# A change to a kernel

A Trainium2 kernel in Tile for eight cores. Each change is traced through the code before it is run; then its result is given, and at the end why.

## The reference

~~~python
import numpy as np
import jax
import jax.numpy as jnp
def _softmax(x, axis=-1):
    return jax.nn.softmax(x, axis=axis)
def _gelu(x):
    return jax.nn.gelu(x, approximate=True)
def _silu(x):
    return jax.nn.silu(x)
def _sigmoid(x):
    return jax.nn.sigmoid(x)
def _layernorm(x, axis=-1, eps=1e-05):
    m = jnp.mean(x, axis=axis, keepdims=True)
    v = jnp.var(x, axis=axis, keepdims=True)
    return (x - m) / jnp.sqrt(v + eps)
def _scatter_add(tgt, idx, src, axis=0):
    return tgt.at[idx].add(src)
def _segment_sum(src, seg, n):
    return jax.ops.segment_sum(src, seg, n)
kernel_name = 'mk_sandwich_d1_jaxref_r4_ffcc90'
def setup_float32(seed: int=0):
    np.random.seed(seed)
    _w = jnp.asarray
    def _L0_attn_setup():
        import jax, jax.numpy as jnp
        import numpy as np
        DIM = 512
        N_HEADS = 32
        N_KV_HEADS = 8
        HEAD_DIM = 64
        REPEATS = N_HEADS // N_KV_HEADS
        SLIDING_WINDOW = 256
        EPS = 1e-06
        B, T = (2, 512)
        def _alibi_slopes(n):
            r = 2.0 ** (-8.0 / n)
            return jnp.asarray([r ** i for i in range(n)], dtype=jnp.float32)
        def _rms_norm(x, w, eps):
            var = jnp.mean(x * x, axis=-1, keepdims=True)
            return x * jax.lax.rsqrt(var + eps) * w
        key = jax.random.key(0)
        ks = jax.random.split(key, 6)
        s = 0.02
        return {'x': jax.random.normal(ks[0], (B, T, DIM), jnp.float32), 'wq': jax.random.normal(ks[1], (N_HEADS * HEAD_DIM, DIM), jnp.float32) * s, 'wk': jax.random.normal(ks[2], (N_KV_HEADS * HEAD_DIM, DIM), jnp.float32) * s, 'wv': jax.random.normal(ks[3], (N_KV_HEADS * HEAD_DIM, DIM), jnp.float32) * s, 'wo': jax.random.normal(ks[4], (DIM, N_HEADS * HEAD_DIM), jnp.float32) * s, 'q_norm_w': jnp.ones((N_HEADS * HEAD_DIM,), jnp.float32), 'k_norm_w': jnp.ones((N_KV_HEADS * HEAD_DIM,), jnp.float32)}
    _L0_attn_in = _L0_attn_setup()
    def _L0_ffn_setup():
        import jax, jax.numpy as jnp
        import numpy as np
        HIDDEN = 512
        INTER = 1408
        B, S = (2, 512)
        def _ternary(key, shape):
            return jax.random.randint(key, shape, -1, 2).astype(jnp.float32)
        key = jax.random.key(0)
        ks = jax.random.split(key, 7)
        x = jax.random.normal(ks[0], (B, S, HIDDEN), dtype=jnp.float32)
        gate_w = _ternary(ks[1], (INTER, HIDDEN))
        up_w = _ternary(ks[2], (INTER, HIDDEN))
        down_w = _ternary(ks[3], (HIDDEN, INTER))
        gate_s = jax.random.uniform(ks[4], (INTER,), minval=0.01, maxval=0.1, dtype=jnp.float32)
        up_s = jax.random.uniform(ks[5], (INTER,), minval=0.01, maxval=0.1, dtype=jnp.float32)
        down_s = jax.random.uniform(ks[6], (HIDDEN,), minval=0.01, maxval=0.1, dtype=jnp.float32)
        return {'x': x, 'gate_w': gate_w, 'up_w': up_w, 'down_w': down_w, 'gate_s': gate_s, 'up_s': up_s, 'down_s': down_s}
    _L0_ffn_in = _L0_ffn_setup()
    _d = {'L0_attn_x': _L0_attn_in['x'], 'L0_attn_wq': _L0_attn_in['wq'], 'L0_attn_wk': _L0_attn_in['wk'], 'L0_attn_wv': _L0_attn_in['wv'], 'L0_attn_wo': _L0_attn_in['wo'], 'L0_attn_q_norm_w': _L0_attn_in['q_norm_w'], 'L0_attn_k_norm_w': _L0_attn_in['k_norm_w'], 'L0_ffn_gate_w': _L0_ffn_in['gate_w'], 'L0_ffn_up_w': _L0_ffn_in['up_w'], 'L0_ffn_down_w': _L0_ffn_in['down_w'], 'L0_ffn_gate_s': _L0_ffn_in['gate_s'], 'L0_ffn_up_s': _L0_ffn_in['up_s'], 'L0_ffn_down_s': _L0_ffn_in['down_s']}
    _x0 = _d['L0_attn_x']
    _d['L0_attn_x'] = jax.random.normal(jax.random.fold_in(jax.random.key(0), 1), (4, 512, 512), dtype=_x0.dtype)
    del _x0
    return _d
def reference_float32(L0_attn_x, L0_attn_wq, L0_attn_wk, L0_attn_wv, L0_attn_wo, L0_attn_q_norm_w, L0_attn_k_norm_w, L0_ffn_gate_w, L0_ffn_up_w, L0_ffn_down_w, L0_ffn_gate_s, L0_ffn_up_s, L0_ffn_down_s):
    def _L0_attn_ref(x, wq, wk, wv, wo, q_norm_w, k_norm_w):
        import jax, jax.numpy as jnp
        import numpy as np
        DIM = 512
        N_HEADS = 32
        N_KV_HEADS = 8
        HEAD_DIM = 64
        REPEATS = N_HEADS // N_KV_HEADS
        SLIDING_WINDOW = 256
        EPS = 1e-06
        B, T = (2, 512)
        def _alibi_slopes(n):
            r = 2.0 ** (-8.0 / n)
            return jnp.asarray([r ** i for i in range(n)], dtype=jnp.float32)
        def _rms_norm(x, w, eps):
            var = jnp.mean(x * x, axis=-1, keepdims=True)
            return x * jax.lax.rsqrt(var + eps) * w
        bsz, seqlen, _ = x.shape
        xq = _rms_norm(x @ wq.T, q_norm_w, EPS)
        xk = _rms_norm(x @ wk.T, k_norm_w, EPS)
        xv = x @ wv.T
        xq = xq.reshape(bsz, seqlen, N_HEADS, HEAD_DIM).transpose(0, 2, 1, 3)
        xk = xk.reshape(bsz, seqlen, N_KV_HEADS, HEAD_DIM).transpose(0, 2, 1, 3)
        xv = xv.reshape(bsz, seqlen, N_KV_HEADS, HEAD_DIM).transpose(0, 2, 1, 3)
        xk = jnp.repeat(xk, REPEATS, axis=1)
        xv = jnp.repeat(xv, REPEATS, axis=1)
        pos = jnp.arange(seqlen)
        dist = pos[None, :] - pos[:, None]
        slopes = _alibi_slopes(N_HEADS)
        alibi = slopes[:, None, None] * dist.astype(jnp.float32)
        allowed = (dist <= 0) & (dist >= -SLIDING_WINDOW)
        bias = jnp.where(allowed[None], alibi, -jnp.inf)
        scale = 1.0 / jnp.sqrt(jnp.asarray(HEAD_DIM, jnp.float32))
        scores = jnp.einsum('bhtd,bhsd->bhts', xq, xk) * scale + bias[None]
        attn = jax.nn.softmax(scores, axis=-1)
        out = jnp.einsum('bhts,bhsd->bhtd', attn, xv)
        out = out.transpose(0, 2, 1, 3).reshape(bsz, seqlen, N_HEADS * HEAD_DIM)
        return out @ wo.T
    def _L0_ffn_ref(x, gate_w, up_w, down_w, gate_s, up_s, down_s):
        import jax, jax.numpy as jnp
        import numpy as np
        HIDDEN = 512
        INTER = 1408
        B, S = (2, 512)
        def _ternary(key, shape):
            return jax.random.randint(key, shape, -1, 2).astype(jnp.float32)
        b, s, h = x.shape
        xf = x.reshape(b * s, h)
        g = jnp.einsum('th,ih->ti', xf, gate_w) * gate_s
        u = jnp.einsum('th,ih->ti', xf, up_w) * up_s
        hdn = jax.nn.silu(g) * u
        out = jnp.einsum('ti,hi->th', hdn, down_w) * down_s
        return out.reshape(b, s, -1)
    x = L0_attn_x
    x = x + _layernorm(_L0_attn_ref(_layernorm(x, axis=-1), L0_attn_wq, L0_attn_wk, L0_attn_wv, L0_attn_wo, L0_attn_q_norm_w, L0_attn_k_norm_w), axis=-1)
    x = x + _layernorm(_L0_ffn_ref(_layernorm(x, axis=-1), L0_ffn_gate_w, L0_ffn_up_w, L0_ffn_down_w, L0_ffn_gate_s, L0_ffn_up_s, L0_ffn_down_s), axis=-1)
    return x
_drawn_inputs = setup_float32
def setup_float32(seed=0):
    import zlib
    import numpy as np
    out = dict(_drawn_inputs(seed))
    spreads = {'L0_attn_q_norm_w': (1.0, 0.2), 'L0_attn_k_norm_w': (1.0, 0.2)}
    factors = {}
    for name, (base, spread) in spreads.items():
        noise = np.random.default_rng([zlib.crc32(name.encode()), seed]).standard_normal(out[name].shape)
        drawn = base * np.exp(spread * noise) if base else spread * noise
        out[name] = jnp.asarray(drawn.astype(out[name].dtype))
    for name, factor in factors.items():
        out[name] = (out[name] * factor).astype(out[name].dtype)
    return out
def setup_inputs():
    return {k: jnp.asarray(v).astype(jnp.bfloat16) for k, v in setup_float32(0).items()}
def reference(**inputs):
    out = reference_float32(**{k: v.astype(jnp.float32) for k, v in inputs.items()})
    return jax.tree.map(lambda v: v.astype(jnp.bfloat16), out)
~~~

## The kernel

This version passes the check below.

~~~python
import numpy as np
import concourse.bass as bass
import concourse.tile as tile
from concourse import mybir
from concourse.kernels.custom_comms.operand import get_peer_info
from concourse.libnrt import ArmIdentity
from concourse.masks import make_identity
BF = mybir.dt.bfloat16
F32 = mybir.dt.float32
ALU = mybir.AluOpType
ACT = mybir.ActivationFunctionType
ENG = mybir.EngineType
AX = mybir.AxisListType
GROUPS = [list(range(8))]
JS = ("core_a", "core_b")
ALL = ("core_a", "core_b", "hbm")
NH = 32
ND = 4
NV = NH - ND
VC = 66
LOW, HIGH, HIGH_SUM = float(np.exp(-42.0)), float(np.exp(30.0)), float(np.exp(32.0))
def decay_tables():
    s = np.arange(128)[:, None, None]
    off = np.array([0, 128, 256])[None, :, None]
    slope = (2.0 ** (-0.25 * np.arange(ND, NH)))[None, None, :]
    return np.exp(slope * (s - off - 64.0)).astype(np.float32)
def input_shard_spec():
    return {
        "L0_attn_x": (JS, None, None),
        "L0_attn_wq": (JS, "hbm"),
        "L0_attn_wk": (JS, "hbm"),
        "L0_attn_wv": (JS, "hbm"),
        "L0_attn_wo": ("hbm", JS),
        "L0_ffn_gate_w": (ALL, None),
        "L0_ffn_up_w": (ALL, None),
        "L0_ffn_gate_s": (ALL,),
        "L0_ffn_up_s": (ALL,),
        "L0_ffn_down_w": (ALL, None),
        "L0_ffn_down_s": (ALL,),
    }
class Serial:
    def __init__(self, nc, sem):
        self.sem, self.count, self.last = sem, 0, None
        self.vector, self.scalar, self.gpsimd, self.tensor = (
            SerialEngine(self, e) for e in (nc.vector, nc.scalar, nc.gpsimd, nc.tensor))
class SerialEngine:
    def __init__(self, serial, engine):
        self.serial, self.engine = serial, engine
    def __getattr__(self, name):
        op, s, e = getattr(self.engine, name), self.serial, self.engine
        def issue(*args, **kw):
            if s.count and not (s.last == name == "matmul"):
                e.wait_ge(s.sem, s.count)
            op(*args, **kw).then_inc(s.sem, 1)
            s.count += 1
            s.last = name
        return issue
class Scratch:
    def __init__(self, tiles):
        self.tiles, self.turn = tiles, {}
    def tile(self, shape, dtype, name, tag=None, bufs=1):
        ring = self.tiles[tag or name]
        n = self.turn[tag or name] = self.turn.get(tag or name, -1) + 1
        return ring[n % len(ring)]
def kernel(tc, ins, outs):
    with (
        tc.sbuf_pool(name="const", bufs=1) as cp,
        tc.sbuf_pool(name="work", bufs=4) as wp,
        tc.psum_pool(name="ps", bufs=4) as pp,
        tc.manual_schedule(),
    ):
        body(tc, ins, outs, cp, wp, pp)
def body(tc, ins, outs, cp, wp, pp):
    nc = tc.nc
    out = outs[0]
    X = ins["L0_attn_x"]
    par = nc.sync.partition_id() % 2
    def bank(dtype=F32, cols=512, tag="s"):
        return pp.tile([128, cols], dtype, name="ps" + tag, tag=tag, bufs=4 if tag == "s" else 2)
    ident = cp.tile([128, 128], BF, name="ident")
    make_identity(nc, ident[:])
    ones = cp.tile([128, 128], BF, name="ones")
    nc.vector.memset(ones[:], 1.0)
    junk_in = cp.tile([128, 512], BF, name="junk_in", tag="junk")
    nc.vector.memset(junk_in[:], 0.0)
    mhalf = cp.tile([128, 4], F32, name="mhalf")
    nc.vector.memset(mhalf[:], -0.5)
    blk = cp.tile([128, 2], BF, name="blk")
    nc.vector.memset(blk[:], 0.0)
    for h in range(2):
        nc.vector.memset(blk[64 * h:64 * h + 64, h:h + 1], 1.0)
    wk_n = cp.tile([128, 256], BF, name="wk_n")
    nc.scalar.dma_start(out=wk_n[:], in_=ins["L0_attn_wk"][:, :])
    xs = cp.tile([128, 4, 512], BF, name="xs")
    nc.sync.dma_start(
        out=xs[:, 0:2, :],
        in_=X[0, bass.ds((1 - par) * 128, 256), :].rearrange("(t p) d -> p t d", p=128))
    nc.sync.dma_start(out=xs[:, 2, :], in_=X[0, bass.ds((3 - par) * 128, 128), :])
    nc.sync.dma_start(out=xs[:, 3, :], in_=X[0, bass.ds(par * 128, 128), :])
    wq_n = cp.tile([128, 4, 256], BF, name="wq_n")
    wq_v = ins["L0_attn_wq"].rearrange("(h r d) m -> h d r m", h=2, r=4)
    for h in range(2):
        nc.scalar.dma_start(out=wq_n[64 * h:64 * h + 64], in_=wq_v[h])
    wv_n = cp.tile([128, 256], BF, name="wv_n")
    nc.scalar.dma_start(out=wv_n[:], in_=ins["L0_attn_wv"][:, :])
    ftab = nc.inline_tensor(decay_tables(), name="decays")
    fac = cp.tile([128, 3, NV], F32, name="fac")
    nc.sync.dma_start(out=fac[:], in_=ftab[:, :, :])
    warm = cp.tile([128, 1], F32, name="warm")
    nc.scalar.activation(warm[:], mhalf[:, 0:1], ACT.Exp)
    qn = cp.tile([32, 2, 64], BF, name="qn")
    kn = cp.tile([8, 2, 64], BF, name="kn")
    nc.sync.dma_start(
        out=qn[:], in_=ins["L0_attn_q_norm_w"].rearrange("(h o d) -> h o d", o=1, d=64)
        .to_broadcast([32, 2, 64]))
    nc.sync.dma_start(
        out=kn[:], in_=ins["L0_attn_k_norm_w"].rearrange("(h o d) -> h o d", o=1, d=64)
        .to_broadcast([8, 2, 64]))
    table = nc.inline_tensor(
        np.stack([np.zeros((128, 1)), np.ones((128, 1))]).astype(np.float32), name="parity")
    flag = cp.tile([128, 1], F32, name="flag")
    wo_n = cp.tile([128, 2, 512], BF, name="wo_n")
    gun = [cp.tile([88, 2, 512], BF, name=f"{nm}n") for nm in ("gate", "up")]
    sbc = [cp.tile([128, 176], BF, name=f"{nm}c") for nm in ("gate", "up")]
    dn = cp.tile([64, 1408], BF, name="dn", tag="dn")
    dc = cp.tile([128, 64], BF, name="dc")
    def late_loads(after):
        first = nc.sync.dma_start(
            out=wo_n[:], in_=ins["L0_attn_wo"].rearrange("(t p) c -> p t c", p=128))
        tc.add_manual_dep(
            first.ins, after.ins.name,
            mybir.DependencyInfo(mybir.DependencyClass.Sync, mybir.DependencyReason.DATA),
            reason="loads behind the gather")
        nc.sync.dma_start(
            out=flag[:], in_=table[bass.ds(par, 1), :, :].rearrange("a p o -> (a p) o"))
        for i, nm in enumerate(("gate", "up")):
            nc.sync.dma_start(
                out=gun[i][:], in_=ins[f"L0_ffn_{nm}_w"].rearrange("(t p) d -> p t d", t=2))
            nc.sync.dma_start(
                out=sbc[i][:],
                in_=ins[f"L0_ffn_{nm}_s"].rearrange("(o p) -> o p", o=1).to_broadcast([128, 176]))
        nc.sync.dma_start(out=dn[:], in_=ins["L0_ffn_down_w"][:, :])
        nc.sync.dma_start(
            out=dc[:], in_=ins["L0_ffn_down_s"].rearrange("(o p) -> o p", o=1).to_broadcast([128, 64]))
    sk = cp.tile([128, 256], BF, name="sk")
    sq = cp.tile([128, 1024], BF, name="sq")
    sv = cp.tile([128, 256], BF, name="sv")
    so = cp.tile([128, 1024], BF, name="so")
    sgu = cp.tile([128, 8, 176], BF, name="sgu")
    sd = cp.tile([128, 704], BF, name="sd")
    gk = cp.tile([128, 8, 256], BF, name="gk", tag="gk")
    gq = cp.tile([128, 8, 1024], BF, name="gq", tag="gq")
    gv = cp.tile([128, 8, 256], BF, name="gv", tag="gv")
    go = cp.tile([128, 8, 1024], BF, name="go")
    ggu = cp.tile([128, 8, 8, 176], BF, name="ggu")
    gd = cp.tile([128, 8, 704], BF, name="gd")
    st1 = cp.tile([128, 4, 6], F32, name="st1")
    mv1 = cp.tile([128, 4, 2], F32, name="mv1")
    sm1 = cp.tile([128, 1], F32, name="sm1")
    nm1 = cp.tile([128, 4], F32, name="nm1")
    hT = cp.tile([128, 4, 512], BF, name="hT")
    rs1 = cp.tile([128, 4], F32, name="rs1")
    ev1 = cp.tile([128, 4], F32, name="ev1")
    kraw = cp.tile([128, 4, 512], BF, name="kraw", tag="D")
    kT = cp.tile([128, 4, 512], BF, name="kT")
    ksq = cp.tile([128, 4, 512], BF, name="ksq", tag="C")
    rk = cp.tile([128, 4], F32, name="rk")
    V = [cp.tile([128, 8, VC], BF, name=f"V{i}") for i in range(5)]
    for i in range(4):
        nc.gpsimd.memset(V[i][:, :, 64:VC], 1.0)
    dist = cp.tile([128, 3, 128], F32, name="dist")
    nc.gpsimd.iota(dist[:], [[128, 3], [1, 128]], base=0, channel_multiplier=-1,
                   allow_small_or_imprecise_dtypes=True)
    nc.gpsimd.affine_select(out=dist[:], in_=dist[:], pattern=[[128, 3], [1, 128]], base=0,
                            channel_multiplier=-1, compare_op=ALU.is_ge, fill=1.0e6)
    nc.gpsimd.affine_select(out=dist[:], in_=dist[:], pattern=[[-128, 3], [-1, 128]], base=256,
                            channel_multiplier=1, compare_op=ALU.is_ge, fill=1.0e6)
    dec = cp.tile([128, 3, ND, 128], BF, name="dec")
    frep = cp.tile([128, 3, NV, VC], BF, name="frep", tag="frep")
    nc.gpsimd.memset(frep[:, :, :, 65:VC], 1.0)
    rcs = cp.tile([128, 2, 8, 4, 2], F32, name="rcs")
    acc = cp.tile([128, 8], F32, name="acc")
    wcol = cp.tile([128, 4, 4], F32, name="wcol")
    knt = cp.tile([128, 8], F32, name="knt")
    pieces = [(gk, sk), (gq, sq), (gv, sv), (go, so), (ggu, sgu), (gd, sd)]
    with tc.collective(
        replica_groups=GROUPS, shared_outs=[g[:] for g, _ in pieces], sems=len(pieces)
    ) as cc:
        def gather(n):
            g, src = pieces[n]
            cc.remote_dma_broadcast_einops(
                g[:], src[:], remote_sem=cc.sems[n],
                repeat="R p k f -> S p k R f" if g is ggu else "R p f -> S p R f")
            cc.wait_inc(cc.sems[n], 16, acquire=[g[:]])
        def transposes(blocks, tag="s"):
            pt = bank(BF, 1024, tag=tag)
            for o, src in blocks:
                p, n = src.shape[0], src.shape[1]
                nc.tensor.transpose(pt[0:n, o:o + p], src, ident[0:p, 0:p])
            return pt
        def spread_factors(u, q):
            sl = slice(7 * q, 7 * q + 7)
            nc.gpsimd.tensor_copy(frep[:, u, sl, 0:65], fac[:, u, sl].unsqueeze(2).to_broadcast([128, 7, 65]))
        pt = transposes([(128 * k, wk_n[:, 128 * k:128 * k + 128]) for k in range(2)])
        nc.vector.tensor_copy(sk[:], pt[:, 0:256])
        gather(0)
        for k in range(2):
            pt = transposes([(128 * r, wq_n[:, r, 128 * k:128 * k + 128]) for r in range(4)])
            if k == 0:
                nc.vector.tensor_copy(sq[:, 0:512], pt[:, 0:512])
            else:
                nc.scalar.copy(sq[:, 512:1024], pt[:, 0:512])
        gather(1)
        svp = transposes([(128 * k, wv_n[:, 128 * k:128 * k + 128]) for k in range(2)], tag="f")
        for q in range(4):
            spread_factors(0, q)
        hn = [wp.tile([128, 512], BF, name="hn", bufs=4) for _ in range(4)]
        def bn(i):
            nc.vector.bn_stats(st1[:, i, :], xs[:, i, :])
        def ag(i):
            nc.vector.bn_aggr(mv1[:, i, :], st1[:, i, :])
        def neg(i):
            nc.vector.tensor_scalar(nm1[:, i:i + 1], mv1[:, i, 0:1], -1.0, None, op0=ALU.mult)
        def centre(i):
            nc.scalar.activation(hn[i][:], xs[:, i, :], ACT.Identity, bias=nm1[:, i:i + 1])
        def flip(i):
            pt = transposes([(128 * k, hn[i][:, 128 * k:128 * k + 128]) for k in range(4)])
            nc.vector.tensor_copy(hT[:, :, 128 * i:128 * i + 128],
                                  pt[:, 0:512].rearrange("p (k t) -> p k t", k=4))
        junk = bank(tag="O")
        def heat(n):
            for _ in range(n):
                nc.tensor.matmul(junk[:], lhsT=ones[:], rhs=junk_in[:], start=True, stop=True)
        heat(5)
        bn(0)
        bn(1)
        ag(0)
        neg(0)
        bn(2)
        ag(1)
        neg(1)
        ag(2)
        nc.scalar.activation(hn[3][:], xs[:, 3, :], ACT.Copy, accum_out=sm1[:])
        centre(0)
        nc.vector.tensor_scalar(hn[2][:], xs[:, 2, :], mv1[:, 2, 0:1], None, op0=ALU.subtract)
        nc.vector.tensor_scalar(nm1[:, 3:4], sm1[:], 1.0 / 512, None, op0=ALU.mult)
        nc.vector.tensor_scalar(hn[3][:], xs[:, 3, :], nm1[:, 3:4], None, op0=ALU.subtract)
        centre(1)
        flip(0)
        heat(1)
        flip(2)
        flip(3)
        flip(1)
        late_loads(nc.scalar.copy(sv[:], svp[:, 0:256]))
        gather(2)
        bn(3)
        ag(3)
        nc.vector.tensor_scalar(rs1[:], mv1[:, :, 1], 1e-5, None, op0=ALU.add)
        nc.vector.tensor_scalar(ev1[:], rs1[:], 1e-6, None, op0=ALU.mult)
        for q in range(4):
            spread_factors(1, q)
        nc.gpsimd.tensor_tensor(rs1[:], rs1[:], mhalf[:], op=ALU.pow)
        for j in range(4):
            ps = bank()
            for kt in range(4):
                nc.tensor.matmul(
                    ps[:], lhsT=gk[:, 2 * j + kt // 2, 128 * (kt % 2):128 * (kt % 2) + 128],
                    rhs=hT[:, kt, :], start=kt == 0, stop=kt == 3)
            nc.scalar.activation(ksq[:, j, :], ps[:], ACT.Square)
            nc.scalar.activation(dec[:, 0:3, j, :], dist[:], ACT.Exp, scale=-(2.0 ** (-0.25 * j)))
            nc.vector.tensor_copy(kraw[:, j, :], ps[:])
        def rsqrt(dst, scale, eps):
            nc.vector.scalar_tensor_tensor(dst, dst, scale, eps, op0=ALU.mult, op1=ALU.add)
            nc.gpsimd.tensor_tensor(dst, dst, mhalf[:, 0:dst.shape[1]], op=ALU.pow)
        def k_sums():
            hk = bank(tag="O")
            for t in range(4):
                for j in range(4):
                    c = (t * 4 + j) * 2
                    nc.tensor.matmul(hk[:, c:c + 2], lhsT=ksq[:, j, 128 * t:128 * t + 128],
                                     rhs=blk[:], start=True, stop=True)
            nc.vector.reduce_sum(rk[:], hk[:, 0:32].rearrange("p (t c) -> p t c", t=4), axis=AX.X)
            rsqrt(rk[:], 1.0 / 512, ev1[:])
        pt = bank(BF, 1024, tag="O")
        nc.tensor.transpose(pt[:, 0:32], qn[:].rearrange("h i d -> h (i d)"), ident[0:32, 0:32])
        nc.tensor.transpose(pt[:, 32:40], kn[:].rearrange("h i d -> h (i d)"), ident[0:8, 0:8])
        nc.vector.tensor_scalar(knt[:], pt[:, 32:40], 0.125, None, op0=ALU.mult)
        for h in range(2):
            sl = slice(64 * h, 64 * h + 64)
            qv = pt[sl, 0:32].rearrange("p (j h r) -> p j h r", j=4, h=2)[:, :, h, :]
            kv = knt[sl].rearrange("p (j h) -> p j h", h=2)[:, :, h:h + 1].to_broadcast([64, 4, 4])
            nc.vector.tensor_tensor(wcol[sl], qv, kv, op=ALU.mult)
        qT = [[None] * 4 for _ in range(2)]
        qsq, qw, rqs, hss = [None] * 2, [None] * 2, [None] * 2, [None] * 2
        for qt in range(2):
            qsq[qt] = [cp.tile([128, 512], BF, name=f"qsq{qt}{j}", tag=f"qsq{j}") for j in range(4)]
            qw[qt] = [cp.tile([128, 512], BF, name=f"qw{qt}{j}", tag=f"qw{j}") for j in range(4)]
        qps = {}
        def q_mm(qt, j, r0, r1, tag="f"):
            if r0 == 0:
                qps[qt, j] = bank(tag=tag)
            ps = qps[qt, j]
            for r in range(r0, r1):
                for kt in range(4):
                    o = ((kt % 2) * 4 + r) * 128
                    nc.tensor.matmul(
                        ps[:, 128 * r:128 * r + 128], lhsT=gq[:, 2 * j + kt // 2, o:o + 128],
                        rhs=hT[:, kt, 256 + 128 * qt:384 + 128 * qt], start=kt == 0, stop=kt == 3)
        def q_evac(qt, j):
            ps = qps[qt, j]
            nc.scalar.activation(qsq[qt][j][:], ps[:], ACT.Square)
            nc.vector.tensor_tensor(
                qw[qt][j][:].rearrange("p (r t) -> p r t", r=4), ps[:].rearrange("p (r t) -> p r t", r=4),
                wcol[:, j, :].unsqueeze(2).to_broadcast([128, 4, 128]), op=ALU.mult)
        def q_sums(qt, tag):
            hs = bank(tag=tag)
            for j in range(4):
                for r in range(4):
                    c = (4 * j + r) * 2
                    nc.tensor.matmul(hs[:, c:c + 2], lhsT=qsq[qt][j][:, 128 * r:128 * r + 128],
                                     rhs=blk[:], start=True, stop=True)
            rq = cp.tile([128, 1], F32, name=f"rq{qt}")
            nc.vector.reduce_sum(rq[:], hs[:, 0:32], axis=AX.X)
            rsqrt(rq[:], 1.0 / 2048, ev1[:, 2 + qt:3 + qt])
            rqs[qt] = rq
        def diag(cols, nm):
            n = len(cols)
            dg = cp.tile([128, n, 128], BF, name=f"dg{nm}", tag=f"dg{n}")
            for t, c in enumerate(cols):
                nc.vector.tensor_scalar(dg[:, t, :], ident[:], c, None, op0=ALU.mult)
            return dg
        def spread(dg, nm, tag, copy):
            n = dg.shape[1]
            sp = bank(tag=tag)
            nc.tensor.matmul(sp[:, 0:128 * n], lhsT=ones[:], rhs=dg[:].rearrange("p t c -> p (t c)"),
                             start=True, stop=True)
            b = cp.tile([128, n, 128], BF, name=f"sp{nm}", tag=f"sp{n}")
            copy(b[:].rearrange("p t c -> p (t c)"), sp[:, 0:128 * n])
            return b
        rqb = {}
        def q_spread(qt, tag):
            rqb[qt] = spread(diag([rqs[qt][:]], f"q{qt}"), f"q{qt}", tag, nc.vector.tensor_copy)
        def q_scale(qt, j):
            t = qT[qt][j] = cp.tile([128, 512], BF, name=f"qT{qt}{j}")
            nc.vector.tensor_tensor(
                t[:].rearrange("p (r t) -> p r t", r=4),
                qw[qt][j][:].rearrange("p (r t) -> p r t", r=4),
                rqb[qt][:].to_broadcast([128, 4, 128]), op=ALU.mult)
        gv_v = gv[:].rearrange("p (j x) f -> p j x f", x=2)
        vps = {}
        def v_mm(i, k0, k1, tag="f"):
            if k0 == 0:
                vps[i] = bank(tag=tag)
            for kt in range(k0, k1):
                nc.tensor.matmul(
                    vps[i][:], lhsT=hT[:, kt, 128 * i:128 * i + 128],
                    rhs=gv_v[:, :, kt // 2, 128 * (kt % 2):128 * (kt % 2) + 128],
                    start=kt == 0, stop=kt == 3)
        def v_evac(i):
            nc.scalar.activation(V[i][:, :, 0:64], vps[i][:].rearrange("p (g d) -> p g d", g=8),
                                 ACT.Copy, scale=rs1[:, i:i + 1])
        vd = {}
        for slot, u in ((0, 2), (1, 1), (2, 0), (3, 0), (4, 1)):
            vd[slot] = cp.tile([128, NV, VC], BF, name=f"vd{slot}")
        def v_decay(slot, u, j):
            g0, g1 = max(2 * j, ND // 4), 2 * j + 2
            sl = slice(4 * g0 - ND, 4 * g1 - ND)
            eng = nc.gpsimd if u == 1 else nc.vector
            eng.tensor_tensor(
                vd[slot][:, sl].rearrange("p (g r) d -> p g r d", r=4),
                V[slot][:, g0:g1, :].unsqueeze(2).to_broadcast([128, g1 - g0, 4, VC]),
                frep[:, u, sl].rearrange("p (g r) d -> p g r d", r=4), op=ALU.mult)
        def send_wo(t):
            pt = transposes([(256 * r + 128 * t, wo_n[:, t, 128 * r:128 * r + 128]) for r in range(4)], tag="O")
            nc.scalar.copy(
                so[:].rearrange("p (r t f) -> p r t f", r=4, t=2)[:, :, t, :],
                pt[:, 0:1024].rearrange("p (r t f) -> p r t f", r=4, t=2)[:, :, t, :])
            if t == 1:
                gather(3)
        def send_gu(i):
                pt = transposes([(k * 176 + 88 * t, gun[i][:, t, 128 * k:128 * k + 128])
                                 for t in range(2) for k in range(4)], tag="f")
                pv = pt[:, 0:704].rearrange("p (k f) -> p k f", k=4)
                sb = sbc[i][:].unsqueeze(1).to_broadcast([128, 4, 176])
                nc.vector.tensor_tensor(sgu[:, 4 * i:4 * i + 4, :], pv, sb, op=ALU.mult)
                if i == 1:
                    gather(4)
        def send_d():
            pt = transposes([(64 * m, dn[:, 128 * m:128 * m + 128]) for m in range(11)], tag="f")
            nc.vector.tensor_tensor(
                sd[:].rearrange("p (m f) -> p m f", m=11), pt[:, 0:704].rearrange("p (m f) -> p m f", m=11),
                dc[:].unsqueeze(1).to_broadcast([128, 11, 64]), op=ALU.mult)
            gather(5)
        def k_scale(j):
            nc.vector.tensor_tensor(kT[:, j, :], kraw[:, j, :], rkb.rearrange("p t c -> p (t c)"), op=ALU.mult)
        def v_flag():
            nc.vector.tensor_scalar(V[4][:], V[0][:], flag[:], None, op0=ALU.mult)
        q_mm(1, 0, 0, 4)
        q_evac(1, 0)
        k_sums()
        q_mm(1, 1, 0, 4)
        q_evac(1, 1)
        q_mm(1, 2, 0, 4, "s")
        dgk = diag([rk[:, t:t + 1] for t in range(4)], "k")
        q_evac(1, 2)
        q_mm(1, 3, 0, 4, "s")
        q_evac(1, 3)
        rkb = spread(dgk, "k", "O", nc.scalar.copy)[:]
        v_mm(3, 0, 4)
        for q in range(4):
            spread_factors(2, q)
        q_sums(1, "O")
        v_mm(0, 0, 4)
        k_scale(0)
        k_scale(1)
        v_evac(3)
        send_wo(0)
        q_spread(1, "O")
        send_wo(1)
        q_scale(1, 0)
        v_evac(0)
        q_scale(1, 1)
        UNITS = (((0, 2), (2, 0), (1, 1)), ((3, 0), (4, 1)))
        a_t = [cp.tile([128, 2048], BF, name=f"a{qt}", tag=("gv", "gk")[qt]) for qt in range(2)]
        aT = [cp.tile([128, 16, 128], BF, name=f"aT{qt}", tag=("D", "aT")[qt]) for qt in range(2)]
        pairs = [(qt, j, n) for qt in (1, 0) for j in range(4) for n in range(len(UNITS[qt]))]
        sps, probs = {}, {}
        def scores(k):
            qt, j, n = pairs[k]
            slot = UNITS[qt][n][0] % 4
            sps[k] = []
            for h in range(2):
                sl = slice(64 * h, 64 * h + 64)
                ps = bank()
                nc.tensor.matmul(ps[:], lhsT=kT[sl, j, 128 * slot:128 * slot + 128],
                                 rhs=qT[qt][j][sl, :], start=True, stop=True)
                sps[k].append(ps)
        def exps(k):
            qt, j, n = pairs[k]
            u = UNITS[qt][n][1]
            for h in range(2):
                g = 2 * j + h
                p = wp.tile([128, 512], BF, name="p", bufs=12)
                if g == 0:
                    i = 3 * qt + n
                    nc.scalar.activation(p[:], sps[k][h][:], ACT.Exp, accum_out=acc[:, i:i + 1])
                else:
                    nc.scalar.activation(p[:], sps[k][h][:], ACT.Exp)
                if 4 * g < ND:
                    nc.vector.tensor_tensor(
                        p[:], p[:], dec[:, u, 4 * g:4 * g + 4, :].rearrange("p r t -> p (r t)"), op=ALU.mult)
                elif u in (0, 2):
                    sgn = 1 if u == 0 else -1
                    pv = p[:].rearrange("p (r t) -> p r t", r=4)
                    nc.gpsimd.affine_select(
                        out=pv, in_=pv, pattern=[[0, 4], [sgn, 128]], base=0,
                        channel_multiplier=-sgn, compare_op=ALU.is_ge, fill=0.0)
                probs[qt, j, n, h] = p
        def pv(qt, j):
            for h in range(2):
                g = 2 * j + h
                O = bank(tag="O")
                for r in range(4):
                    for n, (slot, u) in enumerate(UNITS[qt]):
                        head = 4 * g + r
                        rhs = V[slot][:, g, :] if head < ND else vd[slot][:, head - ND, :]
                        nc.tensor.matmul(
                            O[:, VC * r:VC * r + VC], lhsT=probs[qt, j, n, h][:, 128 * r:128 * r + 128],
                            rhs=rhs, start=n == 0, stop=n == len(UNITS[qt]) - 1)
                Ov = O[:, 0:4 * VC].rearrange("p (r c) -> p r c", c=VC)
                nc.vector.reciprocal(rcs[:, qt, g], Ov[:, :, 64:VC])
                nc.vector.tensor_tensor(
                    a_t[qt][:, 256 * g:256 * g + 256].rearrange("p (r d) -> p r d", r=4),
                    Ov[:, :, 0:64], rcs[:, qt, g, :, 0:1].to_broadcast([128, 4, 64]), op=ALU.mult)
        def flip_a(qt, j):
            pt = transposes([(128 * i, a_t[qt][:, 512 * j + 128 * i:512 * j + 128 * i + 128])
                             for i in range(4)], tag="f")
            nc.vector.tensor_copy(aT[qt][:, 4 * j:4 * j + 4, :],
                                  pt[:, 0:512].rearrange("p (i t) -> p i t", i=4))
        go_v = go[:].rearrange("p s (r f) -> p s r f", r=4)
        ggu_v = ggu[:].rearrange("p k s f -> p k (s f)")
        x1 = cp.tile([128, 2, 512], F32, name="x1", tag="C")
        hd = cp.tile([128, 2, 11, 128], BF, name="hd", tag="frep")
        h2T = [cp.tile([128, 4, 128], BF, name=f"h2T{qt}") for qt in range(2)]
        ys = {}
        def norm_stats(src, nm):
            st = cp.tile([128, 6], F32, name=f"st{nm}")
            mv = cp.tile([128, 2], F32, name=f"mv{nm}")
            sc = cp.tile([128, 2], F32, name=f"sc{nm}")
            nc.vector.bn_stats(st[:], src)
            nc.vector.bn_aggr(mv[:], st[:])
            nc.vector.tensor_scalar(sc[:, 1:2], mv[:, 1:2], 1e-5, None, op0=ALU.add)
            nc.gpsimd.tensor_tensor(sc[:, 1:2], sc[:, 1:2], mhalf[:, 0:1], op=ALU.pow)
            return mv, sc
        def centred(src, mv, sc):
            nc.vector.tensor_scalar(sc[:, 0:1], mv[:, 0:1], -1.0, None, op0=ALU.mult)
            t = wp.tile([128, 512], F32, name="t", bufs=2)
            nc.scalar.activation(t[:], src, ACT.Identity, bias=sc[:, 0:1])
            return t
        def scaled_add(dst, t, sc, add):
            nc.vector.scalar_tensor_tensor(dst, t[:], sc[:, 1:2], add, op0=ALU.mult, op1=ALU.add)
        def proj_mm(qt, i0, i1, tag):
            if i0 == 0:
                ys[qt] = bank(tag=tag)
            for i in range(i0, i1):
                nc.tensor.matmul(ys[qt][:], lhsT=aT[qt][:, i, :],
                                 rhs=go_v[:, 2 * (i // 4):2 * (i // 4) + 2, i % 4, :],
                                 start=i == 0, stop=i == 15)
        norm, h2s, dgs = {}, {}, {}
        def proj_stats(qt, b=""):
            norm[qt] = norm_stats(ys[qt][:], f"2{qt}{b}")
        def proj_centre(qt):
            norm[qt] = centred(ys[qt][:], *norm[qt]), norm[qt][1]
        def proj_add(qt, b=""):
            h2s[qt] = cp.tile([128, 512], BF, name=f"h2{qt}{b}", tag=f"qsq{qt}")
            scaled_add(h2s[qt][:], *norm[qt], hn[2 + qt][:])
            norm[qt] = norm_stats(h2s[qt][:], f"3{qt}{b}")
        def proj_diag(qt, b=""):
            dgs[qt] = cp.tile([128, 128], BF, name=f"dh{qt}{b}", tag=f"dh{qt}")
            nc.vector.tensor_scalar(dgs[qt][:], ident[:], norm[qt][1][:, 1:2], None, op0=ALU.mult)
        def proj_flip(qt, tag="s"):
            pt = bank(tag=tag)
            for k in range(4):
                nc.tensor.matmul(pt[:, 128 * k:128 * k + 128], lhsT=h2s[qt][:, 128 * k:128 * k + 128],
                                 rhs=dgs[qt][:], start=True, stop=True)
            pv = pt[:].rearrange("p (k t) -> p k t", k=4)
            nc.scalar.copy(h2T[qt][:, 0:2], pv[:, 0:2])
            nc.vector.tensor_copy(h2T[qt][:, 2:4], pv[:, 2:4])
        def residual(qt):
            nc.scalar.activation(x1[:, qt, :], h2s[qt][:], ACT.Identity, bias=mv1[:, 2 + qt, 0:1])
        gps = {}
        def gate_up_mm(qt, m0, tag="s"):
            n = min(2, 11 - m0)
            ps = gps[qt, m0] = bank(tag=tag)
            for gu in range(2):
                for e in range(n):
                    for k in range(4):
                        o = (2 * gu + e) * 128
                        nc.tensor.matmul(
                            ps[:, o:o + 128],
                            lhsT=ggu_v[:, 4 * gu + k, 128 * (m0 + e):128 * (m0 + e) + 128],
                            rhs=h2T[qt][:, k, :], start=k == 0, stop=k == 3)
        def gate_up_act(qt, m0):
            n = min(2, 11 - m0)
            ps = gps[qt, m0]
            th = wp.tile([128, 256], F32, name="th", bufs=3)
            c = 128 * n
            nc.scalar.activation(th[:, 0:c], ps[:, 0:c], ACT.Silu)
            nc.vector.tensor_tensor(
                hd[:, qt, m0:m0 + n, :].rearrange("p m t -> p (m t)"), th[:, 0:c],
                ps[:, 256:256 + c], op=ALU.mult)
        def gate_up(qt, m0, tag="s"):
            gate_up_mm(qt, m0, tag)
            gate_up_act(qt, m0)
        def down_mm(qt, m0=0, m1=11, tag="O"):
            if m0 == 0:
                ys[qt] = bank(tag=tag)
            for m in range(m0, m1):
                nc.tensor.matmul(ys[qt][:], lhsT=hd[:, qt, m, :],
                                 rhs=gd[:, :, 64 * m:64 * m + 64], start=m == 0, stop=m == 10)
        def final_norm(qt, b=""):
            mv, sc = norm_stats(ys[qt][:], f"4{qt}{b}")
            t = centred(ys[qt][:], mv, sc)
            scaled_add(gq[:, 0, 512 * qt:512 * qt + 512], t, sc, x1[:, qt, :])
        cnt = cp.tile([128, 3], F32, name="cnt")
        cntb = cp.tile([128, 3], BF, name="cntb")
        tot = cp.tile([1, 1], F32, name="tot")
        fl = cp.tile([1, 1], mybir.dt.int32, name="fl")
        okt = cp.tile([128, 64], F32, name="okt", tag="junk")
        def check_sums():
            sums = rcs[:].rearrange("p q g r c -> p (q g r) c")
            for i, (src, limit, op) in enumerate((
                    (sums[:, :, 0], 1.0 / LOW, ALU.is_le), (sums[:, :, 1], 1.0 / HIGH, ALU.is_ge),
                    (acc[:, 0:5], HIGH_SUM, ALU.is_le))):
                nc.vector.tensor_scalar(okt[:, 0:src.shape[1]], src, limit, None, op0=op, op1=ALU.add,
                                        accum_out=cnt[:, i:i + 1])
            nc.vector.tensor_copy(cntb[:], cnt[:])
        def count_sums():
            ps = bank(tag="f")
            nc.tensor.matmul(ps[0:1, 0:3], lhsT=ones[:, 0:1], rhs=cntb[:], start=True, stop=True)
            nc.vector.reduce_sum(tot[:], ps[0:1, 0:3], axis=AX.X)
            nc.vector.tensor_scalar(fl[:], tot[:], 128.0 * (64 + 64 + 5) - 0.5, None, op0=ALU.is_lt)
        def attend(qt):
            nu = len(UNITS[qt])
            c = 128 * nu
            dq = wp.tile([128, 512], F32, name="t", bufs=2)
            dv = dq[:, 0:c].rearrange("p (u s) -> p u s", u=nu)
            for n, (slot, u) in enumerate(UNITS[qt]):
                nc.gpsimd.iota(dv[:, n], [[-1, 128]], base=128 * u, channel_multiplier=1,
                               allow_small_or_imprecise_dtypes=True)
                if u == 0:
                    nc.gpsimd.affine_select(out=dv[:, n], in_=dv[:, n], pattern=[[-1, 128]], base=0,
                                            channel_multiplier=1, compare_op=ALU.is_ge, fill=1.0e30)
                elif u == 2:
                    nc.gpsimd.affine_select(out=dv[:, n], in_=dv[:, n], pattern=[[1, 128]], base=0,
                                            channel_multiplier=-1, compare_op=ALU.is_ge, fill=1.0e30)
                if slot == 4:
                    gone = wp.tile([128, 1], F32, name="gone", bufs=1)
                    nc.vector.tensor_scalar(gone[:], flag[:], -1.0e30, 1.0e30, op0=ALU.mult, op1=ALU.add)
                    nc.vector.tensor_scalar(dv[:, n], dv[:, n], gone[:], None, op0=ALU.add)
            for head in range(NH):
                g, r = head // 4, head % 4
                j, sl = g // 2, slice(64 * (g % 2), 64 * (g % 2) + 64)
                ps = bank(tag="f")
                for n, (slot, u) in enumerate(UNITS[qt]):
                    nc.tensor.matmul(ps[:, 128 * n:128 * n + 128], lhsT=qT[qt][j][sl, 128 * r:128 * r + 128],
                                     rhs=kT[sl, j, 128 * (slot % 4):128 * (slot % 4) + 128],
                                     start=True, stop=True)
                sc = wp.tile([128, 512], F32, name="t", bufs=2)
                nc.vector.scalar_tensor_tensor(sc[:, 0:c], dq[:, 0:c], -(2.0 ** (-0.25 * head)), ps[:, 0:c],
                                               op0=ALU.mult, op1=ALU.add)
                m = wp.tile([128, 2], F32, name="m", bufs=2)
                nc.vector.reduce_max(m[:, 0:1], sc[:, 0:c], axis=AX.X)
                nc.vector.tensor_scalar(m[:, 0:1], m[:, 0:1], -1.0, None, op0=ALU.mult)
                p = wp.tile([128, 512], BF, name="p", bufs=12)
                nc.scalar.activation(p[:, 0:c], sc[:, 0:c], ACT.Exp, bias=m[:, 0:1], accum_out=m[:, 1:2])
                nc.vector.reciprocal(m[:, 1:2], m[:, 1:2])
                pt = transposes([(128 * n, p[:, 128 * n:128 * n + 128]) for n in range(nu)], tag="f")
                pT = wp.tile([128, 512], BF, name="p", bufs=12)
                nc.scalar.copy(pT[:, 0:c], pt[:, 0:c])
                O = bank(tag="f")
                for n, (slot, u) in enumerate(UNITS[qt]):
                    nc.tensor.matmul(O[:, 0:64], lhsT=pT[:, 128 * n:128 * n + 128],
                                     rhs=V[slot % 4][:, g, 0:64], start=n == 0, stop=n == nu - 1)
                nc.vector.tensor_scalar(a_t[qt][:, 64 * head:64 * head + 64], O[:, 0:64], m[:, 1:2], None,
                                        op0=ALU.mult)
            for j in range(4):
                flip_a(qt, j)
        def redo():
            nonlocal nc, cp, wp, pp
            kept = nc, cp, wp, pp
            f32, bf = F32, BF
            small = {f"{nm}{k}{qt}b": [cp.tile([128, w], F32, name=f"{nm}{k}{qt}b")]
                     for nm, w in (("st", 6), ("mv", 2), ("sc", 2)) for k in (2, 3, 4) for qt in (0, 1) if k < 4 or qt == 1}
            tiles = Scratch(dict(
                small,
                t=[wp.tile([128, 512], F32, name="t", bufs=2) for _ in range(2)],
                p=[wp.tile([128, 512], BF, name="p", bufs=12) for _ in range(2)],
                th=[wp.tile([128, 256], F32, name="th", bufs=3)],
                m=[wp.tile([128, 2], F32, name="m", bufs=1)],
                gone=[wp.tile([128, 1], F32, name="gone", bufs=1)],
                qsq0=[h2s[0]], qsq1=[h2s[1]], dh0=[dgs[0]], dh1=[dgs[1]]))
            banks = [bank(tag="f") for _ in range(2)]
            turn = [0]
            class Banks:
                def tile(self, shape, dtype, name, tag, bufs):
                    turn[0] += 1
                    b = banks[turn[0] % 2]
                    return b if dtype == F32 else b[:].bitcast(BF)
            sem = tc.alloc_semaphore("redo")
            with tc.If(bad != 0):
                done = {}
                with tc.tile_critical(name="redo", done=done):
                    nc, cp, wp, pp = Serial(nc, sem), tiles, tiles, Banks()
                    redo_body()
                    used = [t for ring in tiles.tiles.values() for t in ring] + banks + V[:4] + a_t + aT + h2T
                    used += qT[0] + qT[1] + hn[2:] + [kT, flag, go, ggu, gd, mv1, mhalf, ident, x1, hd, gq]
                    done[sem, nc.count] = [t[:] for t in used]
            nc, cp, wp, pp = kept
        def redo_body():
            for qt in (1, 0):
                attend(qt)
                proj_mm(qt, 0, 16, "f")
                proj_stats(qt, "b")
                proj_centre(qt)
                proj_add(qt, "b")
                proj_diag(qt, "b")
                proj_flip(qt, "f")
                residual(qt)
                for m0 in range(0, 11 if qt == 1 else 4, 2):
                    gate_up(qt, m0, "f")
                if qt == 1:
                    down_mm(1, tag="f")
                    final_norm(1, "b")
        vd1 = lambda qt, j, n: (lambda: v_decay(*UNITS[qt][n], j))
        call = lambda f, *a: (lambda: f(*a))
        fill = {
            0: [call(q_scale, 1, 2), call(q_scale, 1, 3), call(v_flag), vd1(1, 0, 0), vd1(1, 0, 1),
                call(q_mm, 0, 0, 0, 4), call(q_evac, 0, 0)],
            1: [vd1(1, 1, 1), call(q_mm, 0, 1, 0, 4), call(q_evac, 0, 1), call(k_scale, 2), vd1(1, 1, 0)],
            2: [call(q_mm, 0, 2, 0, 4), call(q_evac, 0, 2), call(pv, 1, 0)],
            3: [vd1(1, 2, 1), call(q_mm, 0, 3, 0, 4), call(q_evac, 0, 3), call(k_scale, 3), call(flip_a, 1, 0),
                vd1(1, 2, 0)],
            4: [call(q_sums, 0, "O"), call(v_mm, 1, 0, 4), call(v_evac, 1), call(pv, 1, 1)],
            5: [vd1(1, 3, 1), call(v_mm, 2, 0, 4), call(v_evac, 2), call(q_spread, 0, "O"), call(flip_a, 1, 1),
                call(q_scale, 0, 0), vd1(1, 3, 0)],
            6: [call(send_gu, 0), call(pv, 1, 2), call(q_scale, 0, 1)],
            7: [call(send_gu, 1), vd1(0, 0, 2), call(flip_a, 1, 2), call(q_scale, 0, 2)],
            8: [call(pv, 1, 3), vd1(0, 0, 0), vd1(0, 0, 1), call(q_scale, 0, 3), call(proj_mm, 1, 0, 2, "f")],
            9: [vd1(0, 1, 2), call(proj_mm, 1, 2, 5, "f")],
            10: [call(flip_a, 1, 3), vd1(0, 1, 0), vd1(0, 1, 1), call(proj_mm, 1, 5, 7, "f")],
            11: [call(proj_mm, 1, 7, 8, "f"), call(pv, 0, 0)],
            12: [vd1(0, 2, 2), vd1(0, 2, 1), call(proj_mm, 1, 8, 10, "f")],
            13: [call(flip_a, 0, 0), call(proj_mm, 1, 10, 12, "f"), call(send_d)],
            14: [vd1(0, 2, 0), call(proj_mm, 1, 12, 13, "f"), call(pv, 0, 1), vd1(0, 3, 1)],
            15: [vd1(0, 3, 2), call(proj_mm, 1, 13, 15, "f"), vd1(0, 3, 0)],
            16: [call(flip_a, 0, 1), call(proj_mm, 1, 15, 16, "f"), call(proj_stats, 1)],
            17: [call(proj_centre, 1), call(pv, 0, 2)],
            18: [call(proj_add, 1), call(proj_mm, 0, 0, 3, "f")],
            19: [call(proj_mm, 0, 3, 8, "f"), call(flip_a, 0, 2), call(proj_diag, 1)],
        }
        scores(0)
        for k in range(len(pairs)):
            if k + 1 < len(pairs):
                scores(k + 1)
            exps(k)
            for f in fill[k]:
                f()
        nc.scalar.activation(warm[:], mhalf[:, 0:1], ACT.Silu)
        pv(0, 3)
        proj_flip(1)
        proj_mm(0, 8, 12, "f")
        flip_a(0, 3)
        gate_up(1, 0)
        proj_mm(0, 12, 16, "f")
        proj_stats(0)
        gate_up_mm(1, 2)
        proj_centre(0)
        gate_up_act(1, 2)
        gate_up_mm(1, 4)
        proj_add(0)
        gate_up_act(1, 4)
        gate_up(1, 6)
        gate_up(1, 8)
        proj_diag(0)
        gate_up(1, 10)
        check_sums()
        down_mm(1, 0, 6)
        proj_flip(0)
        down_mm(1, 6, 11)
        residual(1)
        residual(0)
        count_sums()
        gate_up(0, 0)
        gate_up(0, 2)
        bad = nc.values_load(fl[0:1, 0:1], engines=[ENG.PE, ENG.DVE, ENG.Activation, ENG.Pool], min_val=0,
                             max_val=1, skip_runtime_bounds_check_because="a comparison writes 0 or 1")
        final_norm(1)
        redo()
    where = {}
    for n in range(128):
        arm = ArmIdentity(n, n=128)
        where[arm.logical] = arm.pa
    with tc.collective(replica_groups=GROUPS, shared_outs=[gq[:]], sems=2) as cc:
        def finish(qt):
            cols = slice(512 * qt, 512 * qt + 512)
            for arm in tc.SwitchCoreId([ENG.Pool], n=128):
                r = arm.logical % 8
                if r == 0:
                    if qt == 1:
                        cc.wait_entry_barrier(synchronizes=[gq[:]])
                    engines = sum(
                        bin(get_peer_info(where[arm.logical + q], arm.pa).peer_dma_mask).count("1")
                        for q in range(1, 8))
                    cc.wait_inc(cc.sems[qt], engines, acquire=[gq[:, 1:8, cols]])
                else:
                    peer = get_peer_info(arm.pa, where[arm.logical - r])
                    cc.remote_dma(
                        gq[:, r, cols], gq[:, 0, cols], remote_sem=cc.sems[qt], pid=peer.peer_pid,
                        routing_id=peer.peer_routing_id, dma_engine_mask=peer.peer_dma_mask)
            src = gq[:].rearrange("p (j x) f -> p j x f", x=2)
            for x in range(2):
                row = (3 - x) * 128 if qt == 0 else x * 128
                eng = nc.sync if x == 0 or qt == 1 else nc.scalar
                eng.dma_start(out=out[:, row:row + 128, :].rearrange("j p f -> p j f"),
                              in_=src[:, :, x, cols])
        finish(1)
        for m0 in (4, 6, 8, 10):
            gate_up(0, m0)
        down_mm(0)
        final_norm(0)
        finish(0)
~~~

## The check

Each version is built for the chip and then run in the instruction-level simulator with its race detector on. The run must end, and the outputs must be finite and agree with the reference within bounds. A version can fail by a data race, a semaphore race, a deadlock, NaN or inf, wrong values, a read of memory that it has not written, or a refusal by the build. The simulator fills memory that was never written with NaN and refuses most reads of bytes that still belong to an earlier tile. Tile gives a tile its slot at its first write; tiles of one tag take their slots in the order in which the code first writes them, while other ready work may be reordered; a deadlock over slots is found when the kernel is built. The race detector takes semaphore waits and drains, with what follows from them, as order. Queue order serves between TensorE's matmuls and transposes, except in the row-tile case below; on another engine it does not order a compute instruction's write after an earlier compute instruction's read, whatever the distance. It also counts as data races, when nothing orders them, two engines on one PSUM bank and 32-partition quadrant, reads included; two matmuls from different row tiles of one tiling mode into one bank and quadrant; and two Pool instructions in which different Q7 cores both read or both write the same 16 partitions, the cores being counted from each operand's start partition. A wait on an engine's compute instruction covers its earlier compute instructions. Most reads of SBUF or PSUM bytes last written under another tensor's name are refused, padding included.

## Change 1, to the kernel above

~~~diff
--- before.py
+++ after.py
@@ -43,6 +43,9 @@
         self.sem, self.count, self.last = sem, 0, None
         self.vector, self.scalar, self.gpsimd, self.tensor = (
             SerialEngine(self, e) for e in (nc.vector, nc.scalar, nc.gpsimd, nc.tensor))
+    def finish(self, end):
+        self.vector.engine.wait_ge(self.sem, self.count)
+        self.vector.engine.sem_inc(end, 1)
 class SerialEngine:
     def __init__(self, serial, engine):
         self.serial, self.engine = serial, engine
@@ -579,12 +582,12 @@
             ps = bank(tag="f")
             nc.tensor.matmul(ps[0:1, 0:3], lhsT=ones[:, 0:1], rhs=cntb[:], start=True, stop=True)
             nc.vector.reduce_sum(tot[:], ps[0:1, 0:3], axis=AX.X)
-            nc.vector.tensor_scalar(fl[:], tot[:], 128.0 * (64 + 64 + 5) - 0.5, None, op0=ALU.is_lt)
+            nc.vector.tensor_scalar(fl[:], tot[:], 128.0 * (64 + 64 + 5) + 0.5, None, op0=ALU.is_lt)
         def attend(qt):
             nu = len(UNITS[qt])
             c = 128 * nu
-            dq = wp.tile([128, 512], F32, name="t", bufs=2)
-            dv = dq[:, 0:c].rearrange("p (u s) -> p u s", u=nu)
+            dv = dist[:, 0:nu, :]
+            dq = dist[:].rearrange("p u s -> p (u s)")
             for n, (slot, u) in enumerate(UNITS[qt]):
                 nc.gpsimd.iota(dv[:, n], [[-1, 128]], base=128 * u, channel_multiplier=1,
                                allow_small_or_imprecise_dtypes=True)
@@ -647,15 +650,17 @@
                     turn[0] += 1
                     b = banks[turn[0] % 2]
                     return b if dtype == F32 else b[:].bitcast(BF)
-            sem = tc.alloc_semaphore("redo")
+            sem, end = tc.alloc_semaphore("redo"), tc.alloc_semaphore("redone")
             with tc.If(bad != 0):
                 done = {}
                 with tc.tile_critical(name="redo", done=done):
                     nc, cp, wp, pp = Serial(nc, sem), tiles, tiles, Banks()
                     redo_body()
                     used = [t for ring in tiles.tiles.values() for t in ring] + banks + V[:4] + a_t + aT + h2T
-                    used += qT[0] + qT[1] + hn[2:] + [kT, flag, go, ggu, gd, mv1, mhalf, ident, x1, hd, gq]
-                    done[sem, nc.count] = [t[:] for t in used]
+                    used += qT[0] + qT[1] + hn[2:] + [kT, flag, go, ggu, gd, mv1, mhalf, ident, x1, hd, gq, dist]
+                    done[sem, nc.count] = []
+                    nc.finish(end)
+                    done[end, 1] = [t[:] for t in used]
             nc, cp, wp, pp = kept
         def redo_body():
             for qt in (1, 0):
~~~

### Trace

**1. The diff, hunk by hunk.**
- `Serial.finish(end)` adds a wait on `sem` at `count` and a `sem_inc(end, 1)`, both on the raw Vector engine.
- The limit in `count_sums` goes from 17023.5 to 17024.5. This touches `fl` and therefore `bad`.
- In `attend`, `dq`/`dv` move from a scratch tile of tag `t` to `dist` ([128, 3, 128] F32).
- `redo` allocates a second semaphore, adds `dist` to `used`, and registers `done[sem, count]` with an empty list and `done[end, 1]` with the tiles.

**2. The threshold.** `128.0 * (64 + 64 + 5)` is 17024. `sums[:, :, 0]` has 2·8·4 = 64 columns, `sums[:, :, 1]` has 64 and `acc[:, 0:5]` has 5. Thus `tot` is at most 17024, and `tot < 17024.5` is always true. `fl` is 1 and `tc.If(bad != 0)` is taken on every core. The redo branch, never entered before on good data, now produces the output and must be traced as live code.

**3. The old `t` ring.** `Scratch.tile` returns `ring[n % 2]`. Formerly `dq` took n=0, head 0's `sc` n=1, and head 1's `sc` n=2, which is `dq`'s own tile. The distances would have been destroyed from head 1 on. With `dist`, `sc` alternates ring[0] and ring[1], and nothing else in the redo writes `dist`. That overwrite is gone.

**4. Does anyone still need `dist`?** Its only readers are the four `dec` activations, `ACT.Exp, scale=-(2.0 ** ...)`, in the K loop. `acc` comes from ScalarE exponentials that follow them, and `acc` leads through `check_sums`, `cnt`, `fl` and `bad` to the branch. Pool's first iota thus comes after those reads by data flow, apart from any wait that Tile adds. Nothing after `redo` reads `dist`.

**5. Shapes of `dist`.** For qt=1, nu=2 and c=256; `dv` is `dist[:, 0:2, :]` and `dq[:, 0:256]` covers the same contiguous bytes. For qt=0, nu=3, c=384, all of it. Every used column is first written by an iota. Pool writes F32 in SBUF, which is legal. The `scalar_tensor_tensor` reads `dq` from SBUF and only `ps` from PSUM, within the one-PSUM-input rule on the Trainium skill's page "PSUM — Partial Sum Buffer".

**6. Values of the mask.** The iota gives 128u + t − s. For u=0 the select keeps t − s ≥ 0. For u=2 it keeps s − t ≥ 0, so the distance is at most 256, matching the window. Blocked places hold 1e30; the smallest slope is 2^-7.75, giving about −4.6e27, finite, and exp gives 0. For slot 4, `gone` is 1e30 where flag is 0, and 0 where flag is 1. The diagonal unit always leaves one valid key, so no sum is zero.

**7. One head by hand.** Calls to `Banks.tile` alternate: head 0 uses `ps`=banks[1], `pt`=banks[0] (bitcast to BF), `O`=banks[1]. Head 1 starts at banks[0]. `ps` is consumed by the DVE before `O` overwrites its bank, and `pt` is copied to `pT` before the `O` matmuls. `p` and `pT` take p-ring slots 0 and 1. The single `m` is rewritten by the next head only after `O` was scaled. Head 31 has g=7, r=3 and writes `a_t` columns 1984 to 2047, the layout of `pv`. PV reads `V[slot % 4]` columns 0 to 63, the undecayed V. Sound.

**8. Order inside the critical section.** Each operation issues `e.wait_ge(s.sem, s.count)` first, except a matmul after a matmul. Can a later increment satisfy an earlier wait? Wait value c requires all c earlier increments, and operation c+1 cannot run sooner, matmul runs being on one queue whose matmuls complete in program order. Consecutive score matmuls in a head share one row tile; different halves are separated by waits. Pool's iota and select are also separated. The first iota has no such wait, since count is 0, but step 4 orders it against readers of `dist`.

**9. The rest of the redo.** `flip_a` fills `aT`; `proj_mm` reads it with `go`. `st21b`, `mv31b`, `sc41b` and the like match the keys made in `small`. `h2s` and `dgs` reuse their live tiles through tags `qsq*` and `dh*`. `centred` takes a `t` slot after the last `sc` was read. `proj_flip`, `gate_up` and `down_mm` take alternating banks, each evacuated first; for qt=1 `ys` is read by `final_norm` before another bank call. For qt=0 only m0 = 0 and 2 are redone; m0 = 4 to 10, `down_mm(0)` and `final_norm(0)` follow after `redo` with the new `h2T[0]` and `x1[:, 0]`. The numbers are complete.

**10. Are the inputs still live?** `kT`, `qT`, `V[:4]`, `hn[2:]`, `go`, `ggu`, `gd` have no later tile on their slots before the redo. `a_t` and `aT` own the slots they took from `gv`, `gk` and kraw's `D`. `hd` and `x1` own `frep` and `C`. No stale-name read appears.

**11. The exit signal.** `sem_inc` is handled by the sequencer, and the same page warns that such an increment does not show completion of earlier engine work. Here `wait_ge(self.sem, self.count)` stands before it on the same engine, and all `count` increments are attached to instructions. `end` reaches 1 only after all have completed. It has one increment and is waited at 1, so no second increment can meet it.

**12. Is the tile list complete?** Rings, banks, `V[:4]`, `a_t`, `aT`, `h2T`, `qT`, `hn[2:]` and the named tiles cover all operands, `dist` included. `gq` is listed, so the remote sends in `finish(1)` are tied to `end`. How Tile treats the empty list for `sem`, and `sem_inc` itself, are in unseen lines; nothing printed speaks against them.

**13. Space and slots.** No tile is added; the `t` ring is still two tiles, both written by `sc` before later `t` tiles. No slot cycle results.

**14. Weighing.** The branch is now certain to run, and its one visible flaw, the overwritten distances, is removed by the same diff. The riskiest new access is the signal `end`, closed by the wait in `finish`; next is the iota into `dist`, closed by the dependency of `bad` on `acc`. The forecast is a pass, with doubt left in the builder's handling of the critical section's exit.

Verdict before the run: it passes the check (chance of passing: 71 in 100).

### Result

The version passed the check.

## Why change 1 passed

A near version gave wrong values:

~~~text
AssertionError: relative error 7.297375e-01 > 2e-2
assert 0.7297374960030791 < 0.02
~~~

From that version to this one:

~~~diff
--- before.py
+++ after.py
@@ -44,4 +44,7 @@
         self.vector, self.scalar, self.gpsimd, self.tensor = (
             SerialEngine(self, e) for e in (nc.vector, nc.scalar, nc.gpsimd, nc.tensor))
+    def finish(self, end):
+        self.vector.engine.wait_ge(self.sem, self.count)
+        self.vector.engine.sem_inc(end, 1)
 class SerialEngine:
     def __init__(self, serial, engine):
@@ -584,6 +587,6 @@
             nu = len(UNITS[qt])
             c = 128 * nu
-            dq = wp.tile([128, 512], F32, name="t", bufs=2)
-            dv = dq[:, 0:c].rearrange("p (u s) -> p u s", u=nu)
+            dv = dist[:, 0:nu, :]
+            dq = dist[:].rearrange("p u s -> p (u s)")
             for n, (slot, u) in enumerate(UNITS[qt]):
                 nc.gpsimd.iota(dv[:, n], [[-1, 128]], base=128 * u, channel_multiplier=1,
@@ -648,5 +651,5 @@
                     b = banks[turn[0] % 2]
                     return b if dtype == F32 else b[:].bitcast(BF)
-            sem = tc.alloc_semaphore("redo")
+            sem, end = tc.alloc_semaphore("redo"), tc.alloc_semaphore("redone")
             with tc.If(bad != 0):
                 done = {}
@@ -655,6 +658,8 @@
                     redo_body()
                     used = [t for ring in tiles.tiles.values() for t in ring] + banks + V[:4] + a_t + aT + h2T
-                    used += qT[0] + qT[1] + hn[2:] + [kT, flag, go, ggu, gd, mv1, mhalf, ident, x1, hd, gq]
-                    done[sem, nc.count] = [t[:] for t in used]
+                    used += qT[0] + qT[1] + hn[2:] + [kT, flag, go, ggu, gd, mv1, mhalf, ident, x1, hd, gq, dist]
+                    done[sem, nc.count] = []
+                    nc.finish(end)
+                    done[end, 1] = [t[:] for t in used]
             nc, cp, wp, pp = kept
         def redo_body():
~~~

The threshold `128.0 * (64 + 64 + 5) + 0.5` is 17024.5, and `tot` cannot exceed 17024, so the redo always runs and supplies the output. It breaks most easily at the distances, which all 32 heads of an `attend` read.

The line that keeps them is `dv = dist[:, 0:nu, :]`, with `dq` a view of the same tile. `dist` is outside the `t` ring, and its earlier readers, the `dec` activations, precede the branch: the g = 0 probabilities are multiplied by `dec`, and their sums in `rcs` reach `bad`.

In the near version `dq` is `t` tile n = 0 of a two-tile `Scratch` ring. Head 1's `sc` is n = 2, the same tile, and is written in place. Heads 0 and 1 are still right. Head 2 takes head 1's scores for distances: a blocked 1e30 has become about -8.4e29, and times -0.707 it turns into a large positive score. Everything stays finite, which fits the message's relative error 0.73. The rule comes from the code: `ring[n % len(ring)]`.

The original kernel has the same overwrite. Its limit of 17023.5 kept the branch untaken.

The near version reported no race without `finish`, so that run gives `end` no role in the failure.

The trace in hindsight. The forecast was right. Steps 2 and 3 decided it: the branch always runs, and `dq` no longer shares a tile with `sc`. Step 4's "only readers" leaves out the two `affine_select` calls on Pool, which read and rewrite `dist` in place before `dec` reads it.

Recounted: 128·133 = 17024; n = 2 is `ring[0]`; head 31 ends at column 2047.

Step 3 is right that the tile is overwritten at head 1; the first wrong head is 2, since head 1 works in place. Step 4 rests on ScalarE order ahead of `acc`, and the check's rule that a wait covers earlier instructions carries it. A direct data chain through `dec` and `rcs` also exists.

Step 12 left the empty list and `sem_inc` to unseen builder lines. The pass settles that both are accepted in this check, not how a chip behaves.

To carry over. When a change makes a dormant fallback run, count each ring tag's calls over several loop trips and check that a value read on every trip does not share a slot with a per-trip temporary.
